# A change to a kernel

A Trainium2 kernel in raw Bass. Each change is traced through the code before it is run; then its result is given, and at the end why.

## The inputs

From the reference program:

~~~python
kernel_name = 'mk_perceiver_d2_seqx_r2_ca94e5'
~~~

The reference program's inputs, by name, type and shape:

~~~text
x: float32 [16, 64, 512]
ctx_1024: float32 [16, 512, 512]
mask_S2_ik0: int32 [512]
L0_xattn_qkv_w: float32 [1536, 512]
L0_xattn_proj_w: float32 [512, 512]
L0_xattn_proj_b: float32 [512]
L0_attn_Wq: float32 [512, 512]
L0_attn_bq: float32 [512]
L0_attn_Wk: float32 [512, 512]
L0_attn_bk: float32 [512]
L0_attn_Wv: float32 [512, 512]
L0_attn_bv: float32 [512]
L0_attn_Wp: float32 [32, 32]
L0_ffn_k0: bool [1024, 2048]
L0_ffn_k1: bool [2048, 2048]
L0_ffn_k2: bool [2048, 512]
L0_ffn_s0: float32 []
L0_ffn_s1: float32 []
L0_ffn_s2: float32 []
L1_xattn_Wq: float32 [512, 512]
L1_xattn_bq: float32 [512]
L1_xattn_Wk: float32 [512, 512]
L1_xattn_bk: float32 [512]
L1_xattn_Wv: float32 [512, 512]
L1_xattn_bv: float32 [512]
L1_attn_Wq: float32 [512, 1024]
L1_attn_bq: float32 [1024]
L1_attn_Wk: float32 [512, 1024]
L1_attn_bk: float32 [1024]
L1_attn_Wv: float32 [512, 1024]
L1_attn_bv: float32 [1024]
L1_attn_Wo: float32 [1024, 512]
L1_attn_bo: float32 [512]
L1_ffn_clip_x: float32 [1]
L1_ffn_clip_down: float32 [1]
L1_ffn_w_gate: float32 [1408, 512]
L1_ffn_w_up: float32 [1408, 512]
L1_ffn_w_down: float32 [512, 1408]
~~~

## The kernel

This version passes the check below. Parts that the changes do not touch are left out, as marked.

~~~python
from contextlib import ExitStack
import numpy as np
import concourse.bass as bass
from concourse import mybir
F32 = mybir.dt.float32
F32R = mybir.dt.float32r
F16 = mybir.dt.float16
BF16 = mybir.dt.bfloat16
U8 = mybir.dt.uint8
I32 = mybir.dt.int32
ALU = mybir.AluOpType
ACT = mybir.ActivationFunctionType
AX_X = mybir.AxisListType.X
P = 128
D = 512
KC = D // P
BATCH, SEQ = 16, 64
TOKENS = BATCH * SEQ
TILES = TOKENS // P
CTX = 512
MC = CTX // P
# ... lines 22 to 33 left out
    def sem(self, stack, name):
        s = self.nc.alloc_semaphore(name)
        self.sems.append(s)
        return s
# ... lines 38 to 41 left out
class Front:
    def __init__(self, core, stack, tag):
        sb = lambda n, s, d=F32: core.sbuf(stack, f"{tag}_{n}", s, d)
# ... lines 45 to 47 left out
        self.xT_hi = sb("xT_hi", [P, KC, 2 * P], F32R)
        self.xT_lo = sb("xT_lo", [P, KC, 2 * P], F32R)
# ... lines 50 to 54 left out
class HeadWeights:
    def __init__(self, core, stack, tag, m_hi, m_lo, wqT, wk_raw, wv_raw, wk_hi, wq_hi, wk_lo, wv_lo, io, scale):
        sb = lambda n, s, d=F32: core.sbuf(stack, f"{tag}_{n}", s, d)
        sem = lambda n: core.sem(stack, f"{tag}_{n}")
        self.core, self.io, self.scale = core, io, scale
        self.wk_raw, self.wv_raw, self.wqT = wk_raw, wv_raw, wqT
        self.wk_hi, self.wq_hi, self.wv_hi = wk_hi[:, :, :], wq_hi[:, :, :], m_hi[:, :, :]
        self.wk_lo, self.wq_lo, self.wv_lo = wk_lo[:, :, :], m_lo[:, :, :], wv_lo[:, :, :]
# ... lines 63 to 65 left out
        self.out_bias = sb("out_bias", [P, D])
# ... lines 67 to 71 left out
        self.small_in = sem("small_in")
# ... lines 73 to 75 left out
        self.hi_ok = sem("split_hi_ok")
        self.lo_ok = sem("split_lo_ok")
        self.G_BANK = [4, 5, 4, 5]
    def load(self, sp):
        io, rows = self.io, lambda w: w.rearrange("(c p) n -> p c n", p=P)
# ... lines 81 to 86 stand in the diff
        sp.dma_start(self.bq_in[:, :], io["s0_bq"]).then_inc(self.small_in, 16)
        sp.dma_start(self.bk_col[:, :], io["s0_bk"]).then_inc(self.small_in, 16)
        sp.dma_start(self.spread[:, :], self.core.spread).then_inc(self.small_in, 16)
        sp.dma_start(self.out_bias[:, :], io["s0_bv"].partition_broadcast(P)).then_inc(self.small_in, 16)
    def square(self, pe):
        pe.wait_ge(self.small_in, 16 * 8)
# ... lines 93 to 125 left out
    def split_queries(self, dve, cs, made):
        for n, c in enumerate(cs):
# ... lines 128 to 133 left out
def cross_attention(core, block, tag, front, qw_sb, kw_sb, m_hi, m_lo, ctx_rows, ctx_cols, qw, kw, vw, out_bias, scale, mask=None, proj=None,
                    biases=None, clip=None, x=None, identity=None, following=None, spare_weights=None, context=None, outputs=None, freed=None, successor=None):
    nc = core.nc
    xres, ident = core.xres, core.ident
    HALF = D // 2
    hands_over = following is not None or successor is not None
    PT = 2 * P
    with ExitStack() as st:
        sb = lambda n, s, d=F32: core.sbuf(st, f"{tag}_{n}", s, d)
        sem = lambda n: core.sem(st, f"{tag}_{n}")
        far = lambda n, s, d=F32, stack=st: stack.enter_context(nc.sbuf_tensor(f"{tag}_{n}", s, d, side="right"))
        if proj is None:
# ... lines 146 to 149 left out
        else:
            with ExitStack() as early:
                vw_sb, proj_sb = (core.sbuf(early, f"{tag}_{n}", [P, KC, D]) for n in ("vw", "proj"))
            v_lo, p_lo = (sb(n, [P, KC, D], F32R) for n in ("v_lo", "p_lo"))
            v_hi, p_hi = spare_weights
        bias_sb = (sb if proj is not None else far)("bias", [P, D])
        if proj is not None:
            mask_i = sb("mask_i", [P, MC], I32)
            mask_sb = sb("mask", [P, MC])
        else:
# ... lines 160 to 171 left out
            clipped = [sb(f"clipped{s}", [P, CTX]) for s in range(2)]
            rowc = [sb(f"rowc{s}", [P, 2]) for s in range(2)]
        slot = lambda n, shape, d=F32: [sb(f"{n}{s}", shape, d) for s in range(2)]
        stats, mv, xn, xT_hi, xT_lo = front.stats, front.mv, front.xn, front.xT_hi, front.xT_lo
        qT = sb("qT", [P, KC, PT])
        e_sb = slot("e", [P, CTX])
        eT = slot("eT", [P, MC, P])
        a_sb = slot("a", [P, D])
        if proj is not None:
            aT_hi = slot("aT_hi", [P, KC, P], F32R)
            aT_lo = slot("aT_lo", [P, KC, P], F32R)
            o_sb = slot("o", [P, KC, 2, SEQ])
            o_hi = slot("o_hi", [P, KC, 2 * SEQ], F32R)
            o_lo = slot("o_lo", [P, KC, 2 * SEQ], F32R)
        else:
# ... lines 187 to 202 stand in the diff
        c_in = [sem(f"context_rows_in{s}") for s in range(2)]
        ct_in = [sem(f"context_cols_in{s}") for s in range(2)]
        m_done = sem("m_done")
        m_hi_ok = sem("m_hi_ok")
        m_lo_ok = sem("m_lo_ok")
# ... lines 208 to 232 left out
        ohi_ok = sem("o_hi_ok")
        olo_ok = sem("o_lo_ok")
        y_done = sem("y_done")
        xb_ok = sem("xb_ok")
# ... lines 237 to 243 stand in the diff
            if freed is not None:
                sp.wait_ge(*freed["weights"])
            for k in range(KC):
                for dst, src in ((qw_sb, qw), (kw_sb, kw)):
                    sp.dma_start(dst[:, k, :], src[k * P:(k + 1) * P, :]).then_inc(qk_in[k], 16)
                if k == 0 and x is not None:
# ... lines 250 to 256 stand in the diff
                sp.dma_start(mask_i[:, :], mask).then_inc(small_in, 16)
            else:
                sp.dma_start(bq_sb[:, :], biases[0]).then_inc(small_in, 16)
                sp.dma_start(bk_sb[:, :], biases[1]).then_inc(small_in, 16)
            if freed is not None:
                sp.wait_ge(*freed["context"])
# ... lines 263 to 279 stand in the diff
                successor.load_small(sp)
            def load_context(i, between=None):
                for s in range(2):
                    sp.wait_ge(s_done, 2 * i + s - 1)
                    for b in range(2):
# ... lines 285 to 302 left out
            if following is not None:
                following.load(sp)
        @block.tensor
        def _(pe):
            def transpose_x(n):
                for s in range(2):
                    pe.wait_ge(xn_ok, 2 * n + s + 1)
# ... lines 310 to 327 stand in the diff
                        pe.wait_ge(*freed["rest"])
# ... lines 329 to 337 stand in the diff
                for c in range(KC):
                    pe.matmul(bank[7][:, c:c + 1], k_mix[:, c * P:(c + 1) * P], ones[:, 0:1], start=True, stop=True, skip_group_check=True)
# ... lines 340 to 348 stand in the diff
                for s in range(2):
                    pe.wait_ge(ct_in[s], 32 * i + 32)
                    for k in range(KC):
                        if s == 0 and k % 2 == 0:
                            pe.wait_ge(qT_ok, 2 * i + k // 2 + 1)
# ... lines 354 to 360 left out
                    if s == 0 and last and following is not None:
                        following.square(pe)
                if last and following is not None:
                    following.fold_bias(pe)
                for s in range(2):
# ... lines 366 to 369 left out
                    if s == 0 and not last:
                        project_queries(i + 1, 0)
# ... lines 372 to 375 left out
                if last and following is not None:
                    following.fold(pe, (0, 1))
                for s in range(2):
# ... lines 379 to 386 left out
                    if s == 0 and last and following is not None:
                        following.fold(pe, (2, 3))
                for s in range(2):
                    if s == 1 and not last:
                        project_queries(i + 1, 1)
# ... lines 392 to 395 left out
                if proj is None:
                    for s in range(2):
                        pe.wait_ge(aT_ok, 2 * i + s + 1)
                        pe.wait_ge(vsplit, 2)
                        for n, (l, r) in enumerate(((aT_hi[s], v_hi), (aT_hi[s], v_lo), (aT_lo[s], v_hi))):
# ... lines 401 to 406 left out
                else:
                    if last and following is not None:
                        pe.wait_ge(xlo_ok, 2 * i + 4)
                    for s in range(2):
                        pe.wait_ge(aT_ok, 2 * i + s + 1)
                        pe.wait_ge(v_lo_ok, 1)
                        for n, (l, r) in enumerate(((aT_hi[s], v_hi), (aT_hi[s], v_lo), (aT_lo[s], v_hi))):
# ... lines 414 to 419 left out
                    for s in range(2):
                        pe.wait_ge(ohi_ok, 2 * i + s + 1)
                        pe.wait_ge(v_lo_ok, 2)
                        for n, (l, r) in enumerate(((o_hi[s], p_hi), (o_hi[s], p_lo), (o_lo[s], p_hi))):
# ... lines 424 to 433 left out
        def _(act):
            act.preload_act_table(ACT.Exp)
            as_chunks = lambda ps: ps.rearrange("p (k n) -> p k n", k=KC)
            def copy_x(n, s):
                act.wait_ge(xT_done, 2 * n + s + 1)
                act.copy(xT_hi[:, :, s * P:(s + 1) * P], as_chunks(bank[X_BANK[s]][:, :])).then_inc(xhi_ok, 1)
            def copy_queries(n, half):
                act.wait_ge(q_done, 2 * n + half + 1)
                if proj is not None:
                    act.mul(qT[:, 2 * half:2 * half + 2, :], bank[Q_BANK[half]][:, :].rearrange("p (a n) -> p a n", a=2), scale).then_inc(qT_ok, 1)
                else:
                    for a in range(2):
                        c = 2 * half + a
# ... lines 447 to 457 stand in the diff
                copy_queries(0, half)
            if proj is None:
                act.wait_ge(v_in, 16 * n_v)
                act.copy(v_hi[:, :, :], vw_sb[:, :, :]).then_inc(vsplit, 1)
            def turn(i, last, first=False):
# ... lines 463 to 465 left out
                for s in range(2):
                    act.wait_ge(max_ok, 2 * i + s + 1)
                    scores = bank[S_BANK[s]] if proj is not None else clipped[s]
                    act.activation(e_sb[s][:, :], scores[:, :], ACT.Exp, bias=small[s][:, 0:1],
                                   accum_out=small[s][:, 1:2]).then_inc(e_ok, 1)
                    if s == 0 and (not last or hands_over):
                        for n in range(2):
                            copy_x(i + 1, n)
# ... lines 474 to 476 left out
                    if proj is None:
# ... lines 478 to 481 left out
                if first and proj is not None:
                    act.wait_ge(v_in, 16 * n_v)
                    act.copy(v_hi[:, :, :], vw_sb[:, :, :]).then_inc(vsplit, 1)
                if last and following is not None:
                    following.copy_queries(act, (0, 1))
                    following.copy_raw(act, following.wk_hi, following.wk_raw)
                for s in range(2):
# ... lines 489 to 493 left out
                    if s == 0 and last and following is not None:
                        following.copy_queries(act, (2, 3))
# ... lines 496 to 502 left out
                if first and proj is not None:
                    act.copy(p_hi[:, :, :], proj_sb[:, :, :]).then_inc(vsplit, 1)
                if proj is not None:
                    for s in range(2):
# ... lines 507 to 512 left out
                        if s == 0 and last and following is not None:
                            following.copy_raw(act, following.wv_hi, following.wv_raw)
# ... lines 515 to 517 left out
        def _(dve):
            as_chunks = lambda ps: ps.rearrange("p (k n) -> p k n", k=KC)
            def layernorm(first, n):
                for s in range(2):
                    dve.bn_stats(stats[:, s, :], xres[:, first + s, :]).then_inc(stats_ok, 1)
                dve.wait_ge(stats_ok, 2 * n + 2)
                dve.memset(core.spare[:, 0:1], 0.0)
                for s in range(2):
                    dve.bn_aggr(mv[:, s, 0:2], stats[:, s, :]).then_inc(var_ok, 1)
                dve.wait_ge(rstd_ok, 2 * n + 2)
                for s in range(2):
                    dve.tensor_scalar(xn[s][:, :], xres[:, first + s, :], mv[:, s, 0:1], mv[:, s, 3:4],
                                      ALU.subtract, ALU.mult).then_inc(xn_ok, 1)
            def split_x(n):
                for s in range(2):
                    dve.wait_ge(xhi_ok, 2 * n + s + 1)
                    at = slice(s * P, (s + 1) * P)
                    dve.tensor_tensor(xT_lo[:, :, at], as_chunks(bank[X_BANK[s]][:, :]), xT_hi[:, :, at].bitcast(F32),
                                      ALU.subtract).then_inc(xlo_ok, 1)
            def row_constants(n):
                dve.wait_ge(xn_ok, 2 * n + 2)
                for s in range(2):
                    if s:
                        dve.wait_ge(dot_ok, 3 * n + 1)
                    dve.tensor_tensor_reduce(dots[:, :], xn[s][:, :], w_row[:, :], 1.0, 0.0, ALU.mult,
                                             ALU.add, rowc[s][:, 0:1]).then_inc(dot_ok, 1)
                dve.wait_ge(dot_ok, 3 * n + 2)
# ... lines 545 to 550 stand in the diff
            if x is not None:
                dve.wait_ge(first_x_in, 16)
            layernorm(0, 0)
            dve.wait_ge(small_in, 16 * n_small)
            if proj is not None:
                dve.tensor_copy(mask_sb[:, :], mask_i[:, :]).then_inc(prep, 1)
# ... lines 557 to 566 stand in the diff
                dve.tensor_scalar(u_col[:, :], bank[7][:, 0:KC], scale, None, ALU.mult)
                dve.tensor_scalar(row0[:, :], bank[7][:, KC:KC + 1], scale, None, ALU.mult).then_inc(dve_prep, 1)
# ... lines 569 to 576 stand in the diff
                    successor.split_lo(dve, 0)
                for s in range(2):
                    if proj is None:
                        dve.wait_ge(s_done, 2 * i + s + 1)
# ... lines 581 to 589 left out
                    if s == 0 and (not last or hands_over):
                        split_x(i + 1)
                    if s == 0 and last and following is not None:
                        following.scale_square(dve)
                if first and proj is None:
                    dve.wait_ge(vsplit, 1)
                    dve.tensor_tensor(v_lo[:, :, :], vw_sb[:, :, :], v_hi[:, :, :].bitcast(F32), ALU.subtract).then_inc(vsplit, 1)
                for s in range(2):
                    dve.wait_ge(e_ok, 2 * i + s + 1)
                    dve.reciprocal(small[s][:, 2:3], small[s][:, 1:2]).then_inc(rinv_ok, 1)
                    if proj is not None:
# ... lines 601 to 604 left out
                if first and proj is not None:
                    dve.wait_ge(vsplit, 1)
                    dve.tensor_tensor(v_lo[:, :, :], vw_sb[:, :, :], v_hi[:, :, :].bitcast(F32), ALU.subtract).then_inc(v_lo_ok, 1)
                if last and following is not None:
                    following.keep_bias(dve)
                    following.split_queries(dve, (0, 1), 0)
                    following.split_raw(dve, following.wk_lo, following.wk_raw, following.wk_hi, 3)
                    following.split_queries(dve, (2, 3), 3)
                if proj is None:
# ... lines 614 to 622 left out
                if first and proj is not None:
                    dve.wait_ge(vsplit, 2)
                    dve.tensor_tensor(p_lo[:, :, :], proj_sb[:, :, :], p_hi[:, :, :].bitcast(F32), ALU.subtract).then_inc(v_lo_ok, 1)
                if proj is not None:
# ... lines 627 to 632 left out
                if last and following is not None:
                    following.split_raw(dve, following.wv_lo, following.wv_raw, following.wv_hi, 6)
                if i + 2 < TILES // 2:
                    layernorm(2 * i + 4, i + 2)
                elif hands_over and not last:
                    layernorm(0, i + 2)
                for s in range(2):
# ... lines 640 to 643 left out
                    dve.tensor_tensor(xres[:, 2 * i + s, :], bank[Y_BANK[s]][:, :], xres[:, 2 * i + s, :], ALU.add).then_inc(x_ok, 1)
# ... lines 645 to 648 left out
        def _(pool):
# ... lines 650 to 654 left out
            if biases is not None:
                pool.wait_ge(small_in, 16 * n_small)
                pool.memset(ones[:, :], 1.0).then_inc(prep, 1)
                for n, (mix, weights, by) in enumerate(((q_mix, qw_sb, bk_sb), (k_mix, kw_sb, bq_sb))):
# ... lines 659 to 671 left out
                pool.wait_ge(mix_ok, 16)
                pool.tensor_tensor(b_sum[:, 2:3], b_sum[:, 0:1], b_sum[:, 1:2], ALU.add).then_inc(prep, 1)
            if x is not None:
                pool.memset(core.minus_half[:, :], -0.5).then_inc(const_ok, 1)
# ... lines 676 to 683 stand in the diff
                    pool.tensor_tensor(xres[:, 2 * i + s, :], xres[:, 2 * i + s, :], bias_sb[:, :], ALU.add).then_inc(xb_ok, 1)
                if i + 2 < TILES // 2 or (hands_over and not last):
                    rstd(i + 2)
            for i in range(TILES // 2):
                turn(i, i == TILES // 2 - 1)
            if successor is not None:
                pool.wait_ge(successor.small_in, 16 * successor.N_SMALL)
# ... lines 691 to 693 left out
                for s in range(2):
                    pool.wait_ge(xn_ok, TILES + s + 1)
                    successor.add_bias(pool, xres, s)
        return x_ok
class Rounding:
    def __init__(self, core, stack, io):
        nc = core.nc
        I = io["f1_wg"].shape[0]
        IC = I // P
        self.I, self.IC = I, IC
# ... lines 704 to 710 left out
        inverse = [internal(f"inverse{m}", [P * n]) for m, n in enumerate(counts)]
# ... lines 712 to 717 left out
        half = I // 2
# ... lines 719 to 734 left out
def head_attention(core, block, tag, heads, front, weights, x_done, sign_weights, sign_inputs, sign_scales):
    nc = core.nc
    xres, ident = core.xres, core.ident
# ... lines 738 to 742 left out
    with ExitStack() as st:
        sb = lambda n, s, d=F32: core.sbuf(st, f"{tag}_{n}", s, d)
        sem = lambda n: core.sem(st, f"{tag}_{n}")
        bq_col, bk_col, bk_spread, out_bias, spread = weights.bq_col, weights.bk_col, weights.bk_spread, weights.out_bias, weights.spread
        wk_hi, wq_hi, wv_hi = weights.wk_hi, weights.wq_hi, weights.wv_hi
        wk_lo, wq_lo, wv_lo = weights.wk_lo, weights.wq_lo, weights.wv_lo
        stats, mv, xn, xT_hi, xT_lo = front.stats, front.mv, front.xn, front.xT_hi, front.xT_lo
# ... lines 750 to 763 left out
        bank = core.bank
# ... lines 765 to 806 left out
        def _(sp):
# ... lines 808 to 810 left out
            sp.dma_start(scales_in[:, :], sign_weights[4].partition_broadcast(P)).then_inc(scales_loaded, 16)
        @block.tensor
        def _(pe):
            def transpose_x(n):
                for s in range(2):
                    pe.wait_ge(xn_ok, 2 * (FIRST + n) + s + 1)
                    for k in range(KC):
                        mm = pe.transpose(bank[X_BANK[s]][:, k * P:(k + 1) * P], xn[s][:, k * P:(k + 1) * P], ident[:, :])
                    mm.then_inc(xT_done, 1)
# ... lines 820 to 825 left out
            def project_transposed(banks, hi, lo, done):
                for g in range(2):
                    for a in range(2):
                        c = 2 * g + a
                        for m, (l, r) in enumerate(((hi, xT_hi), (lo, xT_hi), (hi, xT_lo))):
# ... lines 831 to 834 left out
            def project_values(s):
                for m, (l, r) in enumerate(((xT_hi, wv_hi), (xT_hi, wv_lo), (xT_lo, wv_hi))):
# ... lines 837 to 902 left out
        def _(act):
            act.preload_act_table(ACT.Exp)
            def copy_x(n):
                for s in range(2):
                    act.wait_ge(xT_done, 2 * (FIRST + n) + s + 1)
                    act.copy(xT_hi[:, :, s * P:(s + 1) * P], as_chunks(bank[X_BANK[s]][:, :])).then_inc(xhi_ok, 1)
# ... lines 909 to 917 left out
            def turn(i, first, last):
# ... lines 919 to 947 left out
                if not last:
                    copy_x(i + 1)
# ... lines 950 to 955 left out
        def _(dve):
            def statistics(first, n):
                for s in range(2):
                    dve.bn_stats(stats[:, s, :], xres[:, first + s, :]).then_inc(stats_ok, 1)
# ... lines 960 to 963 left out
            def normalise_x(first, n):
                dve.wait_ge(rstd_ok, 2 * (FIRST + n) + 2)
                for s in range(2):
                    dve.tensor_scalar(xn[s][:, :], xres[:, first + s, :], mv[:, s, 0:1], mv[:, s, 3:4],
                                      ALU.subtract, ALU.mult).then_inc(xn_ok, 1)
            def split_x(n):
                for s in range(2):
                    dve.wait_ge(xhi_ok, 2 * (FIRST + n) + s + 1)
                    at = slice(s * P, (s + 1) * P)
                    dve.tensor_tensor(xT_lo[:, :, at], as_chunks(bank[X_BANK[s]][:, :]),
                                      xT_hi[:, :, at].bitcast(F32), ALU.subtract).then_inc(xlo_ok, 1)
# ... lines 975 to 981 left out
            def attended(i, s):
# ... lines 983 to 991 left out
                dve.tensor_tensor(xres[:, 2 * i + s, :], att[:, :], xres[:, 2 * i + s, :], ALU.add).then_inc(x_ok, 1)
# ... lines 993 to 1007 left out
            def turn(i, first, last):
# ... lines 1009 to 1044 left out
                if not last:
                    split_x(i + 1)
# ... lines 1047 to 1049 left out
                for s in range(2):
                    dve.memset(core.spare[:, 4 + s:5 + s], 0.0)
                    kept = core.stats[:, 2 * i + s, :] if last else fstats[:, s, :]
                    dve.bn_stats(kept, xres[:, 2 * i + s, :]).then_inc(next_stats, 1)
# ... lines 1054 to 1068 left out
        def _(pool):
# ... lines 1070 to 1074 left out
            def normalise_signs(n, again):
# ... lines 1076 to 1080 left out
                for s in range(2):
                    if again:
                        pool.wait_ge(fT_done, 2 * n + s - 1)
                    pool.tensor_scalar(fn[s][:, :], xres[:, 2 * n + s, :], fmv[:, s, 0:1], fmv[:, s, 3:4],
# ... lines 1085 to 1088 left out
            def turn(i, first, last, again=True):
                if not first:
                    normalise_signs(i - 1, again)
                for s in range(2):
                    pool.wait_ge(xn_ok, 2 * (FIRST + i) + s + 1)
                    pool.tensor_tensor(xres[:, 2 * i + s, :], xres[:, 2 * i + s, :], out_bias[:, :], ALU.add).then_inc(xb_ok, 1)
# ... lines 1095 to 1101 left out
class RotaryFront:
    def __init__(self, core, tag, heads, io, scale):
# ... lines 1104 to 1120 left out
        with ExitStack() as early:
# ... lines 1122 to 1138 left out
            self.out_bias = sb("out_bias", [P, D])
# ... lines 1140 to 1148 left out
        sem = lambda n: core.sem(None, f"{tag}_{n}")
        self.small_in = sem("small_in")
# ... lines 1151 to 1161 left out
        self.small_src = (io[f"{tag}_bq"], io[f"{tag}_bv"].partition_broadcast(P), io["rope"], io["past"], io["identity_b"],
                          io[f"{tag}_bk"], io["spread"], io[f"{tag}_bo"].partition_broadcast(P))
        self.small_dst = (self.bq_col[:, :], self.bv_row[:, :], self.tables[:, :, :], self.mask_sb[:, :, :], self.ident_b[:, :],
                          self.bk_col[:, :], self.spread[:, :], self.out_bias[:, :])
        half = lambda t, n: t[:, :, :].rearrange("p c (a n) -> p c a n", a=2)[:, :, :, n * D // 2:(n + 1) * D // 2]
# ... lines 1167 to 1173 left out
    def load_small(self, sp):
        for dst, src in zip(self.small_dst, self.small_src):
            sp.dma_start(dst, src).then_inc(self.small_in, 16)
# ... lines 1177 to 1192 left out
    def scale_bias(self, dve):
        dve.wait_ge(self.small_in, 16 * self.N_SMALL)
        dve.tensor_scalar(self.bq_col[:, :], self.bq_col[:, :], self.scale, None, ALU.mult).then_inc(self.scaled_ok, 1)
    def project_keys(self, pe, g, front, bank):
        for a in range(2):
            c = g + 4 * a
            for m, (l, r) in enumerate(((self.wk_hi, front.xT_hi), (self.wk_lo, front.xT_hi), (self.wk_hi, front.xT_lo))):
# ... lines 1200 to 1205 left out
    def add_bias(self, pool, xres, row):
        pool.tensor_tensor(xres[:, row, :], xres[:, row, :], self.out_bias[:, :], ALU.add).then_inc(self.xb_ok, 1)
class FfnFront:
    def __init__(self, core, tag, weights, clips):
        self.core, self.weights, self.clips, self.tag = core, weights, clips, tag
        I, IC = weights.I, weights.IC
# ... lines 1212 to 1240 left out
        self.bank = [core.bank[n] for n in (2, 3, 2, 3, 6, 7, 2, 3)]
    def open_semaphores(self):
        sem = lambda n: self.core.sem(None, f"{self.tag}_{n}")
# ... lines 1244 to 1254 left out
    def load(self, sp):
        sp.dma_start(self.clip_in[:, :], self.clips.partition_broadcast(P)).then_inc(self.clips_in, 16)
        sp.dma_start(self.gT[:, :, :], self.weights.gate).then_inc(self.gate_in, 16)
        sp.dma_start(self.uT[:, :, :], self.weights.up).then_inc(self.up_in, 16)
        sp.dma_start(self.d_row[:, :], self.weights.step_row.partition_broadcast(P)).then_inc(self.row_in, 16)
# ... lines 1260 to 1285 left out
    def normalise(self, dve, n, t):
# ... lines 1287 to 1289 left out
        dve.tensor_scalar(self.xn[t % 6][:, :], self.core.xres[:, t, :], self.mv[:, t, 0:1], self.rstd[:, t:t + 1],
# ... lines 1291 to 1293 left out
def rotary_attention(core, block, rot, front, x_done, scale, ffn, finished):
    xres, ident = core.xres, core.ident
# ... lines 1296 to 1304 left out
    with ExitStack() as st:
        sem = lambda n: core.sem(st, f"{rot.tag}_{n}")
# ... lines 1307 to 1310 left out
        bq_col, bk_col, bv_row, out_bias = rot.bq_col, rot.bk_col, rot.bv_row, rot.out_bias
        tables, mask_sb, ident_b, spread = rot.tables, rot.mask_sb, rot.ident_b, rot.spread
        stats, mv, xn, xT_hi, xT_lo = front.stats, front.mv, front.xn, front.xT_hi, front.xT_lo
        att = kT[:, 0:GROUPS // 2, :, :].rearrange("p g a n -> p (g a n)")
        prods = [e[:, :].rearrange("p (a n) -> p a n", a=2) for e in e_sb]
        bank = core.bank
# ... lines 1317 to 1323 left out
        small_in, hi_ok, lo_ok, scaled_ok, xb_ok, k_done = rot.small_in, rot.hi_ok, rot.lo_ok, rot.scaled_ok, rot.xb_ok, rot.k_done
# ... lines 1325 to 1349 left out
        n_small = rot.N_SMALL
# ... lines 1351 to 1361 left out
        def _(pe):
            def transpose_x(n):
                for s in range(2):
                    pe.wait_ge(xn_ok, 2 * n + s + 1)
                    for k in range(KC):
                        mm = pe.transpose(bank[X_BANK[s]][:, k * P:(k + 1) * P], xn[s][:, k * P:(k + 1) * P], ident[:, :])
                    mm.then_inc(xT_done, 1)
            def project_transposed(i, first, hi, lo, done, split, groups=range(GROUPS)):
                for g in groups:
# ... lines 1371 to 1376 left out
                    for a in range(2):
                        c = g + GROUPS * a
                        for m, (l, r) in enumerate(((hi, xT_hi), (lo, xT_hi), (hi, xT_lo))):
# ... lines 1380 to 1383 left out
            def project_values(s, banks):
                for n in banks:
                    cols = slice(n * D, (n + 1) * D)
                    for m, (l, r) in enumerate(((xT_hi, wv_hi), (xT_hi, wv_lo), (xT_lo, wv_hi))):
# ... lines 1388 to 1430 left out
            def project_outputs(i, s):
# ... lines 1432 to 1435 left out
                for m, (l, r) in enumerate(((aT_hi, wo_hi), (aT_hi, wo_lo), (aT_lo, wo_hi))):
# ... lines 1437 to 1443 left out
            def turn(i, first, last=False):
# ... lines 1445 to 1448 left out
                if first:
                    pe.wait_ge(*x_done)
                    pe.wait_ge(small_in, 16 * n_small)
# ... lines 1452 to 1486 left out
        def _(act):
            def copy_x(n):
                for s in range(2):
                    act.wait_ge(xT_done, 2 * n + s + 1)
                    act.copy(xT_hi[:, :, s * P:(s + 1) * P], as_chunks(bank[X_BANK[s]][:, :])).then_inc(xhi_ok, 1)
            def turn(i, first, last=False):
                for m, (done, read, col, by) in enumerate(((k_done, k_read, bk_col, 1.0), (q_done, q_read, bq_col, scale))):
# ... lines 1494 to 1528 left out
                else:
                    copy_x(i + AHEAD + 1)
# ... lines 1531 to 1541 left out
        def _(dve):
            def layernorm(first, n):
                for s in range(2):
                    dve.bn_stats(stats[:, s, :], xres[:, first + s, :]).then_inc(stats_ok, 1)
                dve.wait_ge(stats_ok, 2 * n + 2)
                dve.memset(core.spare[:, 0:1], 0.0)
                for s in range(2):
                    dve.bn_aggr(mv[:, s, 0:2], stats[:, s, :]).then_inc(var_ok, 1)
                dve.wait_ge(rstd_ok, 2 * n + 2)
                for s in range(2):
                    dve.tensor_scalar(xn[s][:, :], xres[:, first + s, :], mv[:, s, 0:1], mv[:, s, 3:4],
                                      ALU.subtract, ALU.mult).then_inc(xn_ok, 1)
            def split_x(n):
                for s in range(2):
                    dve.wait_ge(xhi_ok, 2 * n + s + 1)
                    at = slice(s * P, (s + 1) * P)
                    dve.tensor_tensor(xT_lo[:, :, at], as_chunks(bank[X_BANK[s]][:, :]),
                                      xT_hi[:, :, at].bitcast(F32), ALU.subtract).then_inc(xlo_ok, 1)
# ... lines 1560 to 1593 left out
            def add_to_x(i, s):
                dve.wait_ge(y_done, 2 * i + s + 1)
                dve.wait_ge(xb_ok, 2 * i + s + 1)
                dve.tensor_tensor(xres[:, 2 * i + s, :], bank[s][:, :], xres[:, 2 * i + s, :], ALU.add).then_inc(x_ok, 1)
            def row_statistics(i, s):
                dve.wait_ge(x_ok, 2 * i + s + 2)
                dve.memset(core.spare[:, 4 + s:5 + s], 0.0)
                dve.bn_stats(core.stats[:, 2 * i + s, :], xres[:, 2 * i + s, :]).then_inc(next_stats, 1)
            def turn(i, first, last=False):
# ... lines 1603 to 1640 left out
                else:
                    layernorm(next_first, i + AHEAD + 1)
# ... lines 1643 to 1649 left out
                if not last:
                    split_x(i + AHEAD + 1)
# ... lines 1652 to 1675 left out
        def _(pool):
# ... lines 1677 to 1681 left out
            def turn(i, first, last=False):
                for s in range(2):
                    if not first:
                        pool.wait_ge(xn_ok, 2 * (i + AHEAD) + s + 1)
                        rot.add_bias(pool, xres, 2 * i + s)
# ... lines 1687 to 1703 left out
def sign_mlp(core, block, tag, w0_sb, bits, xT_hi, xT_lo, w1, w2, sgn, out_scale, bits_read, finished, rounding):
    nc = core.nc
    xres, ident = core.xres, core.ident
# ... lines 1707 to 1712 left out
    with ExitStack() as st:
        sb = lambda n, s, d=F32: core.sbuf(st, f"{tag}_{n}", s, d)
        sem = lambda n: core.sem(st, f"{tag}_{n}")
# ... lines 1716 to 1766 left out
        def _(sp):
# ... lines 1768 to 1797 left out
            for n, (m, a) in enumerate(parts):
                part = matrices[m]["parts"][a]
                if a == 0:
                    if n:
                        sp.wait_ge(scaled_ok, n)
                    sp.dma_start(inv_row[:, 0:part["span"]], rounding.inverse_row[m].partition_broadcast(P)).then_inc(inv_in, 16)
# ... lines 1804 to 1816 left out
        def _(pe):
# ... lines 1818 to 1823 left out
            def hidden(first, k_chunks, weights, hi, lo, cols):
                with pe.Fori(0, HC // 2) as i:
                    for s in range(2):
# ... lines 1827 to 1829 left out
                        for n, part in enumerate((hi, lo)):
# ... lines 1831 to 1842 left out
            for half in range(HALVES):
# ... lines 1844 to 1846 left out
                hidden(2 * half * HC, KC, lambda f, k: w0_sb[:, k, bass.ts(f, P)], xT_hi, xT_lo, slice(half * HT, (half + 1) * HT))
# ... lines 1848 to 1852 left out
                for t in range(HT // P):
                    pe.wait_ge(y_read, half * (HT // P) + t + 1)
                    for n, part in enumerate((b_hi, b_lo)):
# ... lines 1856 to 1862 left out
        def _(act):
            act.preload_act_table(ACT.Relu)
            for layer in range(2 * HALVES):
                if layer == 1:
                    for s in range(2):
                        act.wait_ge(xT_done, s + 1)
                        act.copy(xT_hi[:, :, (TILES - 2 + s) * P:(TILES - 1 + s) * P],
# ... lines 1870 to 1876 left out
        def _(dve):
# ... lines 1878 to 1880 left out
            for s in range(2):
                dve.tensor_scalar(xn[s][:, :], xres[:, TILES - 2 + s, :], mv[:, s, 0:1], rstd[:, s:s + 1],
                                  ALU.subtract, ALU.mult).then_inc(xn_ok, 1)
            def split_last():
                for s in range(2):
                    dve.wait_ge(xhi_ok, s + 1)
                    at = slice((TILES - 2 + s) * P, (TILES - 1 + s) * P)
                    dve.tensor_tensor(xT_lo[:, :, at], x_bank[s][:, :].rearrange("p (k n) -> p k n", k=KC), xT_hi[:, :, at],
# ... lines 1889 to 1922 left out
            for half in range(HALVES):
# ... lines 1924 to 1944 left out
                for t in range(HT // P):
                    dve.wait_ge(y_done, half * (HT // P) + t + 1)
                    tile = half * (HT // P) + t
                    dve.scalar_tensor_tensor(xres[:, tile, :], y_bank[t % 2][:, :], out_scale[:, 0:1], xres[:, tile, :],
# ... lines 1949 to 1974 left out
def quantized_ffn(core, block, ffn, out):
    xres, weights = core.xres, ffn.weights
# ... lines 1977 to 1982 left out
    with ExitStack() as st:
        sem = lambda n: core.sem(st, f"{ffn.tag}_{n}")
# ... lines 1985 to 2018 left out
        def _(sp):
            out_v = out.rearrange("(t p) d -> t p d", p=P)
            sp.wait_ge(xr_a, 1)
            for t in range(ADDED):
                sp.dma_start(out_v[t, :, :], xres[:, t, :]).then_inc(rows_stored[t], 16)
            sp.wait_ge(sum_ok, 1)
            sp.dma_start(out_v[ADDED, :, :], xres[:, ADDED, :]).then_inc(last_stored, 16)
            for n in range(2):
                cols = slice(n * HD, (n + 1) * HD)
                sp.wait_ge(sum_ok, n + 2)
                sp.dma_start(out_v[ADDED + 1, :, cols], xres[:, ADDED + 1, cols]).then_inc(last_stored, 16)
# ... lines 2030 to 2097 left out
        def _(dve):
# ... lines 2099 to 2142 left out
            def scale_half(n):
# ... lines 2144 to 2148 left out
                dve.tensor_tensor(xres[:, TILES - 1, cols], xres[:, TILES - 1, cols], y32[TILES - 1][:, cols], ALU.add).then_inc(sum_ok, 1)
            dve.wait_ge(row_in, 16)
            for n, (t, chunks) in enumerate(PIECES):
# ... lines 2152 to 2161 left out
            dve.tensor_tensor(xres[:, ADDED, :], xres[:, ADDED, :], y32[ADDED], ALU.add).then_inc(sum_ok, 1)
# ... lines 2163 to 2171 left out
def program(nc, io):
    with ExitStack() as stack:
        core = Core(nc)
        core.xres = core.sbuf(stack, "xres", [P, TILES, D])
        core.ident = core.sbuf(stack, "ident", [P, P])
        core.minus_half = core.sbuf(stack, "minus_half", [P, 1])
        core.eps = core.sbuf(stack, "eps", [P, 1])
        core.stats = core.sbuf(stack, "stats", [P, TILES, 6])
        core.spare = core.sbuf(stack, "spare", [P, 8])
        core.bank = [core.psum(stack, f"bank{n}", [P, D]) for n in range(8)]
        core.identity_b = io["identity_b"]
        core.spread = io["spread"]
# ... lines 2184 to 2187 left out
        with ExitStack() as queries_weights:
            shared = lambda n, s, d=F32: core.sbuf(queries_weights, n, s, d)
            wqT = shared("s0_wqT", [P, KC, D])
            with ExitStack() as early:
                cT0 = core.sbuf(early, "x0_cT0", [P, 2, KC, CTX])
# ... lines 2193 to 2195 left out
            m_hi, m_lo = (shared(f"x0_{n}", [P, KC, D], F32R) for n in ("m_hi", "m_lo"))
            front = Front(core, queries_weights, "x0")
            weights = HeadWeights(core, queries_weights, "s0", m_hi, m_lo, wqT, wk_raw, wv_raw, wk_hi, wq_hi, wk_lo, wv_lo, io, 32 ** -0.5)
            context_stack = ExitStack()
            context = [[cT0, core.sbuf(context_stack, "x0_cT1", [P, 2, KC, CTX])],
                       [core.sbuf(context_stack, f"x0_cN{s}", [P, 2, MC, D]) for s in range(2)]]
            block = phases.enter_context(nc.Block())
            x_done = cross_attention(core, block, "x0", front, qw, kw, m_hi, m_lo, io["ctx_rows"], io["ctx_cols"],
                                     io["x0_qw"], io["x0_kw"], io["x0_vw"], io["x0_pb"], (D // 8) ** -0.5, mask=io["mask"],
                                     proj=io["x0_pw"], x=io["x"], identity=io["identity"], following=weights, spare_weights=spare_weights,
# ... lines 2206 to 2210 left out
            sign_inputs = tuple(sign_stack.enter_context(nc.sbuf_tensor(f"f0_{n}", [P, KC, TOKENS], F16, side="right"))
                                for n in ("xT_hi", "xT_lo"))
# ... lines 2213 to 2217 left out
        finished, core.sems = core.sems, []
        freed = sign_mlp(core, block, "f0", w0, upper, *sign_inputs, io["f0_w1"], io["f0_w2"], sgn, out_scale, bits_read, finished, rounding)
        sign_stack.close()
        mlp_finished, core.sems = core.sems, []
        ffn = FfnFront(core, "f1", rounding, io["f1_clips"])
        rotary = RotaryFront(core, "s1", 16, io, 64 ** -0.5)
        with ExitStack() as st:
# ... lines 2225 to 2227 left out
            context = [[left(f"{n}{s}", [P, 2, KC, CTX]) for s in range(2)] for n in ("cT", "cN")]
# ... lines 2229 to 2233 left out
            m_hi, m_lo = (left(n, [P, KC, D], F32R) for n in ("m_hi", "m_lo"))
            front = Front(core, st, "x1")
            x_done = cross_attention(core, block, "x1", front, qw, kw, m_hi, m_lo, io["ctx_rows"], io["ctx_cols"], io["x1_qw"], io["x1_kw"],
                                     io["x1_vw"], io["x1_vb"], float(1.0 / np.sqrt(D).astype(np.float32)), biases=(io["x1_qb"], io["x1_kb"]),
# ... lines 2238 to 2252 left out
    io = {
        "x": c(np.asarray(inp["x"]).reshape(TOKENS, D)),
        "ctx_rows": c(ctx),
        "ctx_cols": c(ctx.transpose(0, 2, 1)),
        "mask": by_partition(inp["mask_S2_ik0"]),
        "x0_qw": c(qkv[:D]),
# ... lines 2259 to 2286 left out
    half = 32
# ... lines 2288 to 2292 left out
def kernel(**inputs):
# ... lines 2294 to 2297 left out
    io = {n: nc.dram_tensor(f"in_{n}_dram", a.shape, mybir.dt.from_np(a.dtype), kind="ExternalInput").ap() for n, a in arrays.items()}
    io["out"] = nc.dram_tensor(OUT, (TOKENS, D), F32, kind="ExternalOutput").ap()
# ... lines 2300 to 2302 left out
~~~

## The check

Each version is built for the chip and then run in the instruction-level simulator with its race detector on. The run must end, and the outputs must be finite and agree with the reference within bounds. A version can fail by a data race, a semaphore race, a deadlock, NaN or inf, wrong values, a read of memory that it has not written, or a refusal by the build. The simulator fills memory that was never written with NaN and refuses most reads of bytes that still belong to an earlier tile.

## Change 1, to the kernel above

~~~diff
--- before.py
+++ after.py
@@ -81,6 +81,8 @@
         sp.dma_start(self.wqT[:, :, :], rows(io["s0_wqT"])).then_inc(self.raw_in, 16)
         sp.dma_start(self.wk_raw[:, :, :], rows(io["s0_wk"])).then_inc(self.raw_in, 16)
         sp.dma_start(self.wv_raw[:, :, :], rows(io["s0_wv"])).then_inc(self.raw_in, 16)
+    def load_small(self, sp):
+        io = self.io
         sp.wait_ge(self.set_ok, 1)
         for g in range(4):
             sp.dma_start(self.wpT[32 * g:32 * g + 32, 32 * g:32 * g + 32], io["s0_wpT"]).then_inc(self.small_in, 16)
@@ -187,16 +189,21 @@
             aT_hi, aT_lo = outputs
         small = slot("small", [P, 4])
         cT, cN = context if context is not None else (slot("cT", [P, 2, KC, CTX]), slot("cN", [P, 2, MC, D]))
+        if x is not None:
+            idle = sb("idle", [P, CTX], BF16)
+            idle_ok = sem("idle_ok")
         bank = core.bank
         S_BANK = ET_BANK = AT_BANK = [0, 1]
         X_BANK = O_BANK = [2, 3]
         Q_BANK = [4, 5]
         AV_BANK = Y_BANK = [6, 7]
-        M_BANK = [4, 5, 6, 7] if biases is None else [0, 1, 4, 5]
+        M_BANK = [0, 1, 6, 7] if biases is None else [0, 1, 4, 5]
         qk_in = [sem(f"qk_weights_in{k}") for k in range(KC)]
         small_in = sem("small_in")
+        bias_in = sem("bias_in")
         first_x_in = sem("first_x_in")
         ident_in = sem("identity_in")
+        second_x_in = sem("second_x_in")
         rest_x_in = sem("rest_x_in")
         const_ok = sem("constants_set")
         v_in = sem("value_weights_in")
@@ -237,7 +244,7 @@
         x_ok = sem("x_ok")
         rows_v = ctx_rows.rearrange("(t b) (c p) d -> t p b c d", b=2, p=P)
         cols_v = ctx_cols.rearrange("(t b) (c p) m -> t p b c m", b=2, p=P)
-        n_small = 2 if proj is not None else 3
+        n_small = 1 if proj is not None else 2
         n_v = 2 if proj is not None else 1
         @block.sync
         def _(sp):
@@ -250,7 +257,8 @@
                     tiles = x.rearrange("(t p) d -> p t d", p=P)
                     sp.dma_start(xres[:, 0:2, :], tiles[:, 0:2, :]).then_inc(first_x_in, 16)
                     sp.dma_start(ident[:, :], identity).then_inc(ident_in, 16)
-            sp.dma_start(bias_sb[:, :], out_bias.partition_broadcast(P)).then_inc(small_in, 16)
+            if x is None:
+                sp.dma_start(bias_sb[:, :], out_bias.partition_broadcast(P)).then_inc(bias_in, 16)
             if context is not None:
                 sp.dma_start(vw_sb[:, :, :], vw.rearrange("(c p) n -> p c n", p=P)).then_inc(v_in, 16)
             if proj is not None:
@@ -263,17 +271,22 @@
             for s in range(2):
                 for b in range(2):
                     sp.dma_start(cT[s][:, b, :, :], cols_v[s, :, b, :, :]).then_inc(ct_in[s], 16)
-            if x is not None:
-                sp.dma_start(xres[:, 2:TILES, :], tiles[:, 2:TILES, :]).then_inc(rest_x_in, 16)
+                if s == 0 and x is not None:
+                    sp.dma_start(xres[:, 2:4, :], tiles[:, 2:4, :]).then_inc(second_x_in, 16)
             if freed is not None:
                 sp.wait_ge(*freed["rest"])
             for s in range(2):
                 for b in range(2):
                     sp.dma_start(cN[s][:, b, :, :], rows_v[s, :, b, :, :]).then_inc(c_in[s], 16)
+                if s == 0 and x is not None:
+                    sp.dma_start(bias_sb[:, :], out_bias.partition_broadcast(P)).then_inc(bias_in, 16)
+                    sp.dma_start(xres[:, 4:TILES, :], tiles[:, 4:TILES, :]).then_inc(rest_x_in, 16)
             if context is None:
                 sp.dma_start(vw_sb[:, :, :], vw.rearrange("(c p) n -> p c n", p=P)).then_inc(v_in, 16)
             if proj is not None:
                 sp.dma_start(proj_sb[:, :, :], proj.rearrange("(c p) n -> p c n", p=P)).then_inc(v_in, 16)
+            if following is not None:
+                following.load_small(sp)
             if successor is not None:
                 sp.wait_ge(m_done, KC)
                 sp.wait_ge(prep, 2)
@@ -310,18 +323,28 @@
                     for k in range(KC):
                         mm = pe.transpose(bank[X_BANK[s]][:, k * P:(k + 1) * P], xn[s][:, k * P:(k + 1) * P], ident[:, :])
                     mm.then_inc(xT_done, 1)
-            def project_queries(n, half):
+            def project_queries(n, half, first=False):
                 if half == 0:
                     pe.wait_ge(xhi_ok, 2 * n + 2)
                     pe.wait_ge(xlo_ok, 2 * n + 2)
                 for a in range(2):
                     c = 2 * half + a
-                    for m, (l, r) in enumerate(((m_hi, xT_hi), (m_lo, xT_hi), (m_hi, xT_lo))):
+                    for m, (l, r) in enumerate(((m_hi, xT_hi), (m_hi, xT_lo), (m_lo, xT_hi))):
+                        if first and c == 0 and m == 2:
+                            pe.wait_ge(m_lo_ok, KC)
                         for k in range(KC):
                             mm = pe.matmul(bank[Q_BANK[half]][:, a * PT:(a + 1) * PT], l[:, k, c * P:(c + 1) * P], r[:, k, :],
                                            start=(m == 0 and k == 0), stop=(m == 2 and k == KC - 1), skip_group_check=True)
                 mm.then_inc(q_done, 1)
+            if x is not None:
+                pe.wait_ge(idle_ok, 1)
+                for n in range(7):
+                    pe.matmul(bank[4][:, :], idle[:, 0:P], idle[:, :], start=True, stop=True)
             for k in range(KC):
+                if k == KC - 1:
+                    if x is not None:
+                        pe.wait_ge(ident_in, 16)
+                    transpose_x(0)
                 pe.wait_ge(qk_in[k], 32)
                 for c in range(KC):
                     if freed is not None and k == 0 and c == 2:
@@ -329,9 +352,6 @@
                     mm = pe.matmul(bank[M_BANK[c]][:, :], qw_sb[:, k, c * P:(c + 1) * P], kw_sb[:, k, :], start=(k == 0), stop=(k == KC - 1))
                     if k == KC - 1:
                         mm.then_inc(m_done, 1)
-            if x is not None:
-                pe.wait_ge(ident_in, 16)
-            transpose_x(0)
             if biases is not None:
                 pe.wait_ge(prep, 2)
                 pe.matmul(bank[6][:, :], ones[:, :], q_mix[:, :], start=True, stop=True)
@@ -340,9 +360,10 @@
                 mm = pe.matmul(bank[7][:, KC:KC + 1], ones[:, :], b_sum[:, 2:3], start=True, stop=True, skip_group_check=True)
                 mm.then_inc(rows_done, 1)
             pe.wait_ge(m_hi_ok, KC)
-            pe.wait_ge(m_lo_ok, KC)
+            if biases is not None:
+                pe.wait_ge(m_lo_ok, KC)
             for half in range(2):
-                project_queries(0, half)
+                project_queries(0, half, first=True)
             if biases is not None:
                 pe.wait_ge(dve_prep, 1)
             def turn(i, last):
@@ -447,11 +468,11 @@
                         ins = act.activation(qT[:, c, :], bank[Q_BANK[half]][:, a * PT:(a + 1) * PT], ACT.Identity,
                                              bias=u_col[:, c:c + 1], scale=scale)
                     ins.then_inc(qT_ok, 1)
+            for s in range(2):
+                copy_x(0, s)
             for c in range(KC):
                 act.wait_ge(m_done, c + 1)
                 act.copy(m_hi[:, c, :], bank[M_BANK[c]][:, :]).then_inc(m_hi_ok, 1)
-            for s in range(2):
-                copy_x(0, s)
             if proj is None:
                 act.wait_ge(dve_prep, 1)
             for half in range(2):
@@ -545,6 +566,8 @@
                 dve.tensor_tensor(rowc[0][:, 1:2], rowc[0][:, 0:1], row0[:, :], ALU.add)
                 dve.tensor_tensor(rowc[1][:, 1:2], rowc[1][:, 0:1], row0[:, :], ALU.add).then_inc(dot_ok, 1)
                 dve.wait_ge(dot_ok, 3 * n + 3)
+            if x is not None:
+                dve.memset(idle[:, :], 0.0).then_inc(idle_ok, 1)
             if following is not None:
                 following.clear(dve)
             dve.memset(core.spare[:, 1:2], 0.0).then_inc(x_ok, 2)
@@ -557,10 +580,10 @@
                 dve.wait_ge(prep, 1)
                 dve.tensor_scalar(mask_sb[:, :], mask_sb[:, :], 0.0, None, ALU.not_equal).then_inc(prep, 1)
                 dve.wait_ge(prep, 2)
+            split_x(0)
             for c in range(KC):
                 dve.wait_ge(m_hi_ok, c + 1)
                 dve.tensor_tensor(m_lo[:, c, :], bank[M_BANK[c]][:, :], m_hi[:, c, :].bitcast(F32), ALU.subtract).then_inc(m_lo_ok, 1)
-            split_x(0)
             if proj is None:
                 dve.wait_ge(rows_done, 1)
                 dve.tensor_scalar(w_row[:, :], bank[6][:, :], scale, None, ALU.mult)
@@ -569,8 +592,10 @@
                 dve.wait_ge(dve_prep, 1)
                 row_constants(0)
             if x is not None:
+                dve.wait_ge(second_x_in, 16)
+            layernorm(2, 1)
+            if x is not None:
                 dve.wait_ge(rest_x_in, 16)
-            layernorm(2, 1)
             def turn(i, last, first=False):
                 if last and successor is not None:
                     successor.scale_bias(dve)
@@ -676,8 +701,8 @@
                 pool.memset(core.eps[:, :], LN_EPS).then_inc(const_ok, 1)
                 pool.wait_ge(const_ok, 2)
             rstd(0)
-            pool.wait_ge(small_in, 16 * n_small)
             rstd(1)
+            pool.wait_ge(bias_in, 16)
             def turn(i, last):
                 for s in range(2):
                     pool.wait_ge(xn_ok, 2 * i + s + 1)
~~~

### Trace

1. The hunks, in order.
   - `load` loses its eight small DMAs to a new `load_small`.
   - `idle` ([P, 512] BF16) and `idle_ok` appear when `x is not None`. The `M_BANK` list without biases becomes [0, 1, 6, 7]. `bias_in` and `second_x_in` are new.
   - `n_small` drops by one, to 1 and 2.
   - SP: the bias DMA signals `bias_in` and comes late in x0. `xres` is loaded as tiles 2:4 and 4:8. `load_small` is called before the context loop.
   - PE: seven idle matmuls go into bank 4. `transpose_x(0)` moves to the start of k=3. The product order is swapped, and the `m_lo_ok` wait moves into the first group for x0.
   - ACT: `copy_x(0, s)` comes before the `m_hi` copies.
   - DVE: `idle` memset, `split_x(0)` before `m_lo`, and a wait on `second_x_in`.
   - Pool: `rstd(1)` first, then a wait on `bias_in`.

2. Small counts. In x0 the only `small_in` DMA visible is `mask_i`, so the total is 16, and DVE waits for 16 * 1. In x1 the two are `bq_sb` and `bk_sb`, total 32, with DVE and Pool waiting for 16 * 2. `bias_in` gets one 16 in either phase: x1 through `if x is None`, x0 after the s=0 `cN` loads. The only printed reader of `bias_sb` is the Pool add, behind `pool.wait_ge(bias_in, 16)`. The counts match.

3. `following.small_in`: four `wpT` blocks, then `bq_in`, `bk_col`, `spread` and `out_bias`, which makes eight, and `square` waits for 16 * 8. `load_small` waits on `set_ok` >= 1, and its clearing is called by DVE as `following.clear(dve)` near the start, after only the idle memset. SP does not block for long there. Could the earlier DMAs land on live bytes, since `cT0` is freed by `early` before the weights are allocated? `cT0` holds 2*4*512*4 = 16384 bytes. The lines that place `wk_raw` and the others are left out. The printed `m_hi` and `m_lo` (8192 each) come before `Front` and `HeadWeights`, so those two alone fill 16384 bytes before any small buffer. The small buffers therefore lie past `cT0`, while `cT1` and `cN` are allocated after them. No overlap is shown.

4. Idle matmuls. `idle[:, 0:P]` is 128 columns and `idle[:, :]` is 512, so the output is 512 fp32, one bank. The bf16 operands come from SBUF and the output is fp32 PSUM. DVE writes all of `idle` and signals `idle_ok`, and PE waits for 1. Each matmul has start and stop, so no group stays open in bank 4. The next user of bank 4 in x0 is `project_queries` with start=True, also on PE. The Trainium skill's PSUM page says matmuls complete in program order and a starting matmul overwrites. This use is sound.

5. New banks in x0. M products use 0, 1, 6, 7, transposes 2, 3, and queries 4, 5. The k=3 transposes fall inside the open M groups (k=0..2 done, k=3 pending), but clear bits only in banks 2 and 3. Are the M groups disturbed? The same page limits the clearing to the bank written, so they are not. In x1, M uses 0, 1, 4, 5 and is disjoint from 2, 3 too.

6. Query start. PE waits `m_hi_ok` 4, `xhi_ok` 2 and `xlo_ok` 2. For c=0, m=0 reads `m_hi`, m=1 reads `m_hi` with `xT_lo`, and m=2 stops for `m_lo_ok` 4 before reading `m_lo`. The c=1, 2, 3 groups follow in program order. DVE may still be reading banks 0, 1, 6, 7 while PE writes bank 4. These banks differ, so there is no collision. Scores later write banks 0 and 1, after the `m_lo_ok` 4 wait already passed in c=0. The start and stop flags still sit on the first product (m=0, k=0) and the last (m=2, k=3).

7. Does the new order make a cycle? x0: DVE layernorm(0, 0) needs `first_x_in` and Pool rstd(0). PE at k=3 waits `ident_in` and `xn_ok` 1, 2, then transposes. ACT copies x giving `xhi_ok` 2. DVE splits giving `xlo_ok` 2. PE meanwhile continues with M and gives `m_done` 1..4, ACT gives `m_hi_ok`, and DVE gives `m_lo_ok` 4. No stage waits on a later one. x1: Pool first forms the bias mixes, needing `small_in` and its weights, then rstd(0). Lines inside that block are left out, but the visible waits are `small_in` and `mix_ok`. Nothing printed there needs `m_done`, and SP's `m_done` wait comes after all first loads.

8. In x1, `xT_hi` is now written before `m_hi`. Was its first write guarded by `m_done`? Formerly ACT passed `m_done` 4. Now it passes `xT_done`, whose transposes come at k=3, after PE has passed the `freed["rest"]` wait at k=0, c=2 and `qk_in[0..2]`, which carry SP's `freed["weights"]`. The earlier owner's reads stay ordered, for banks 2 and 3 as well.

9. Overwriting `xn` in layernorm(2, 1): DVE has passed `xhi_ok` 2 in `split_x(0)`, and ACT gave that after `xT_done` 2, so the transposes have read `xn`. PE's next transposes into banks 2 and 3 come after `xlo_ok` 2, waited in `project_queries(0, 0)`.

10. `xres` pieces. Tiles 0, 1 are under `first_x_in`, tiles 2, 3 under `second_x_in` before layernorm(2, 1), and tiles 4..7 under `rest_x_in` before any turn, where the next call is layernorm(4, 2). Pool touches tile 2i+s only after `xn_ok` 2i+s+1. For tile 2 that is `xn_ok` 3, after `second_x_in`. For tile 7 it is 8, after `rest_x_in`. Each DMA has its own semaphore, so no partial increments mix.

11. Pool. rstd(1) depends on layernorm(2, 1)'s `var_ok`, which needs no Pool bias add, so waiting for it before `bias_in` is safe. Delaying the bias DMA only delays the add, since DVE adds with `xb_ok` and SP issues the DMA before any wait of `load_context`.

12. Space: `idle` adds 1024 bytes per partition. The total cannot be formed from the printed lines. Allocated after `context`, it moves none of those buffers.

13. Forecast. The riskiest new access is the query matmul that starts before `m_lo` is complete, closed by the inner wait on `m_lo_ok` and the move of M to banks 0, 1, 6, 7. Every traced place closes. What remains is the unseen space total and the left-out Pool lines. A pass is expected.

Verdict before the run: it passes the check (chance of passing: 86 in 100).

### Result

The version passed the check. It also gave the right result on a Trainium2 chip.

## Why change 1 passed

A near version failed with a data race:

~~~text
PsumBankConflict: PSUM bank conflict (core 0): PE WRITE(bank4) and the earlier DVE READ(bank4) both use PSUM bank 4, partitions 0-31, and nothing orders them: the earlier instruction is DVE instruction #15 and engine PE is only synchronized with DVE instructions through #14.
Prior Instruction I-769 : DVE TensorTensor wait:S[x0_m_hi_ok]>=1 out=[dt.float32r@x0_m_lo_set:[[2048, 128], [1, 512]]] in=[dt.float32@bank4_set:[[512, 128], [1, 512]], dt.float32@x0_m_hi_set:[[2048, 128], [1, 512]]] op=AluOpType.subtract  update:S[x0_m_lo_ok]++1
[cut]
~~~

From that version to this one:

~~~diff
--- before.py
+++ after.py
@@ -198,5 +198,5 @@
         Q_BANK = [4, 5]
         AV_BANK = Y_BANK = [6, 7]
-        M_BANK = [4, 5, 6, 7] if biases is None else [0, 1, 4, 5]
+        M_BANK = [0, 1, 6, 7] if biases is None else [0, 1, 4, 5]
         qk_in = [sem(f"qk_weights_in{k}") for k in range(KC)]
         small_in = sem("small_in")
@@ -340,5 +340,5 @@
                 pe.wait_ge(idle_ok, 1)
                 for n in range(7):
-                    pe.matmul(bank[0][:, :], idle[:, 0:P], idle[:, :], start=True, stop=True)
+                    pe.matmul(bank[4][:, :], idle[:, 0:P], idle[:, :], start=True, stop=True)
             for k in range(KC):
                 if k == KC - 1:
@@ -361,4 +361,6 @@
                 mm.then_inc(rows_done, 1)
             pe.wait_ge(m_hi_ok, KC)
+            if biases is not None:
+                pe.wait_ge(m_lo_ok, KC)
             for half in range(2):
                 project_queries(0, half, first=True)
~~~

The easiest place to break is the first query product in x0. `project_queries(0, 0, first=True)` starts with `m_hi` times `xT_hi` into `Q_BANK` 4, and the `m_lo_ok` wait comes only at `m == 2`. PE can therefore write bank 4 while DVE is still forming `m_lo`.

The near version had `M_BANK = [4, 5, 6, 7]`. Its message names DVE's subtract reading bank 4 behind `S[x0_m_hi_ok]>=1`, which is the `m_lo` split for c=0, against a PE write to bank 4. PE was synchronized only through DVE #14, and the reader is #15. The PE instruction is not printed, but it is likely the first query matmul. The kernel before the change also kept M in bank 4, and there the outer `pe.wait_ge(m_lo_ok, KC)` protected it.

Here `M_BANK = [0, 1, 6, 7]` keeps DVE's split reads off banks 4 and 5, and the inner wait protects the `m_lo` data. In x1, M still uses 4 and 5, so the outer wait stays under `if biases is not None`. A version without it in x1 and otherwise like this one was not run.

The deciding rule comes from the message: two engines' accesses to one PSUM bank must be ordered. The Trainium skill's page "PSUM — Partial Sum Buffer" agrees, per bank and quadrant, and says the chip raises an error instead of stalling.

The trace in hindsight. The forecast was right. Step 6 decided it: DVE may still read banks 0, 1, 6, 7 while PE writes bank 4, and these banks differ. That is exactly the separation that the near version lacked. 

Step 6 treats only x0. It never says that x1 shares banks 4 and 5 between M and the queries, and that the retained outer `m_lo_ok` wait covers them.

Steps 3, 7 and 12 touched left-out lines: the placement of `wk_raw` and the others, the Pool mix block, and the space total. The pass settles for the simulator that these give no build refusal, hang or reported race. The chip run adds a right result there.

To carry over. When a wait is moved past the first matmuls of a group, check what it ordered besides its data: another engine may still be reading the PSUM bank those matmuls write. Check this for every setting of the bank list, as x0 and x1 differ here.
